# A change to a kernel

A Trainium2 kernel in Tile. Each change is traced through the code before it is run; then its result is given, and at the end why.

## The inputs

From the reference program:

~~~python
kernel_name = 'mk_flamingo_gated_d2_seqx_r8_8509d0'
~~~

The reference program's inputs, by name, type and shape:

~~~text
x: float32 [4, 512, 128]
ctx_1024: float32 [4, 77, 128]
itok_BxS_8_8191: int32 [4, 512]
itok_BxS2_1_8191: int32 [4, 77]
mask_BxSxS2_if1: int32 [4, 512, 77]
g_xattn: float32 [2]
g_ffn: float32 [2]
L0_xattn_Wq: float32 [128, 128]
L0_xattn_Wk: float32 [128, 128]
L0_xattn_Wv: float32 [128, 128]
L0_xattn_Wo: float32 [128, 128]
L0_xattn_bo: float32 [128]
L0_ffn_w_router: float32 [128, 8]
L0_ffn_w1: float32 [8, 128, 512]
L0_ffn_b1: float32 [8, 512]
L0_ffn_w2: float32 [8, 512, 128]
L0_ffn_b2: float32 [8, 128]
L1_xattn_W_q: float32 [128, 128]
L1_xattn_W_k: float32 [128, 128]
L1_xattn_W_v: float32 [128, 128]
L1_xattn_W_o: float32 [128, 128]
L1_ffn_gate_w: float32 [8, 128]
L1_ffn_w1: float32 [512, 8, 128]
L1_ffn_b1: float32 [8, 512]
L1_ffn_w2: float32 [128, 8, 512]
L1_ffn_b2: float32 [8, 128]
~~~

## The kernel

This version passes the check below.

~~~python
from contextlib import ExitStack
import concourse.bass as bass
import concourse.tile as tile
from concourse import mybir
from concourse._compat import with_exitstack
from concourse.masks import make_identity
F32 = mybir.dt.float32
I32 = mybir.dt.int32
BF16 = mybir.dt.bfloat16
AF = mybir.ActivationFunctionType
ALU = mybir.AluOpType
AX = mybir.AxisListType
P = 128
B, S, D = 4, 512, 128
KV = 77
H, HD = 16, 8
NT = S // P
E, F = 8, 512
NC = F // P
HB = 4
EPS = 1e-5
MASKED = -3e38
INV_SQRT_HD = 1.0 / (HD ** 0.5)
SLOPES = [(2.0 ** (-8.0 / H)) ** i for i in range(1, H + 1)]
CAP = B * S // 2
REGION = 2048
UNUSED = CAP
NFULL, NTAIL = 7, 9
MARKS = CAP // P
NBLK = NFULL + NTAIL
W2_AT, B1_AT, B2_AT = F, 2 * F, 2 * F + NC
WROW = 2 * F + NC + D
BIG = 1000.0
PAY = D + 2
SPARE = NFULL * 256 + NTAIL * P
@with_exitstack
def flamingo_kernel(ctx: ExitStack, tc: tile.TileContext, a: dict, out: bass.AP):
    nc = tc.nc
    PSUM = bass.MemoryType.PSUM
    ENG = mybir.EngineType
    const = ctx.enter_context(tc.tile_pool(name="const", bufs=1))
    wpool = ctx.enter_context(tc.tile_pool(name="weights", bufs=1))
    act = ctx.enter_context(tc.tile_pool(name="act", bufs=2))
    small = ctx.enter_context(tc.tile_pool(name="small", bufs=2))
    blk = ctx.enter_context(tc.tile_pool(name="blk", bufs=2))
    keep = ctx.enter_context(tc.tile_pool(name="keep", bufs=2))
    dram = ctx.enter_context(tc.tile_pool(name="dram", bufs=1, space=bass.MemoryType.DRAM))
    ps_mm = ctx.enter_context(tc.tile_pool(name="ps_mm", bufs=6, space=PSUM))
    ps_o = ctx.enter_context(tc.tile_pool(name="ps_o", bufs=1, space=PSUM))
    ctx.enter_context(tc.manual_schedule(engines={ENG.PE, ENG.Activation, ENG.DVE}))
    def bank():
        return ps_mm.tile([P, 512], F32, tag="mm", name="mm")
    def load(name, shape, src, dtype=F32, eng=None):
        t = wpool.tile(shape, dtype, tag=name, name=name)
        (eng or nc.sync).dma_start(out=t, in_=src)
        return t
    x_sb = [wpool.tile([P, NT, D], F32, tag=f"x{b}", name=f"x{b}") for b in range(B)]
    def load_x(b):
        nc.sync.dma_start(out=x_sb[b], in_=a["x"][b].rearrange("(t p) d -> p t d", p=P))
    load_x(0)
    ctxT = load("ctxT", [P, B * KV], a["ctxT"], eng=nc.scalar)
    W = [{}, {}]
    for l in range(2):
        W[l]["wk"] = load(f"wk{l}", [P, 2, D], a[f"wk{l}"], eng=nc.scalar)
        W[l]["wq"] = load(f"wq{l}", [P, 2, D], a[f"wq{l}"], eng=nc.scalar)
        if l == 0:
            wv = load("wv", [P, 2 * D], a["wv"], eng=nc.scalar)
            gates = wpool.tile([P, 4], F32, tag="gates", name="gates")
            nc.scalar.dma_start(out=gates[:, 0:2], in_=a["g_xattn"].partition_broadcast(P))
            nc.scalar.dma_start(out=gates[:, 2:4], in_=a["g_ffn"].partition_broadcast(P))
        W[l]["wo"] = load(f"wo{l}", [D, D], a[f"wo{l}"])
        W[l]["router"] = load(f"router{l}", [D, E], a[f"router{l}"])
        if l == 0:
            load_x(1)
            bo = wpool.tile([P, D], F32, tag="bo", name="bo")
            nc.sync.dma_start(out=bo, in_=a["bo"].partition_broadcast(P))
    load_x(2)
    load_x(3)
    qpos_i = load("qpos_i", [P, B * NT], a["qpos"], dtype=I32)
    kpos_i = wpool.tile([P, B * KV], I32, tag="kpos_i", name="kpos_i")
    nc.sync.dma_start(out=kpos_i, in_=a["kpos"].partition_broadcast(P))
    msk_i, mskT_i = [], []
    for b in range(B):
        msk_i.append(load(f"msk{b}", [P, NT, KV], a["mask"][b].rearrange("(t p) k -> p t k", p=P), dtype=I32))
        mskT_i.append(load(f"mskT{b}", [KV, S], a["maskT"][b], dtype=I32))
    ident = const.tile([P, P], F32, tag="ident", name="ident")
    make_identity(nc, ident)
    mhalf = const.tile([P, NT], F32, tag="mhalf", name="mhalf")
    nc.gpsimd.memset(mhalf, -0.5)
    def counted(name, shape, pattern, base=0, channel_multiplier=0, dtype=F32):
        t = const.tile(shape, dtype, tag=name, name=name)
        nc.gpsimd.iota(
            t, pattern=pattern, base=base, channel_multiplier=channel_multiplier,
            allow_small_or_imprecise_dtypes=True,
        )
        return t
    prow = counted("prow", [P, 1], [[0, 1]], channel_multiplier=1, dtype=I32)
    slot_i = const.tile([P, 2], I32, tag="slot_i", name="slot_i")
    nc.vector.tensor_scalar(slot_i[:, 0:1], prow, 15, None, ALU.bitwise_and)
    nc.vector.tensor_scalar(slot_i[:, 1:2], prow, 4, 1, ALU.arith_shift_right, ALU.bitwise_and)
    slot = const.tile([P, 2], F32, tag="slot", name="slot")
    nc.vector.tensor_copy(slot, slot_i)
    row_r = const.tile([P, 1], F32, tag="row_r", name="row_r")
    row_p = const.tile([P, 1], F32, tag="row_p", name="row_p")
    nc.vector.tensor_scalar(row_r, slot[:, 0:1], float(HD), None, ALU.is_equal)
    nc.vector.tensor_scalar(row_p, slot[:, 0:1], float(HD + 1), None, ALU.is_equal)
    base_slope = const.tile([P, 1], F32, tag="base_slope", name="base_slope")
    for g in range(HB):
        nc.vector.memset(base_slope[32 * g : 32 * g + 32, :], SLOPES[4 * g])
    k_scale, k_ones, k_slope = [], [], []
    for w in range(2):
        own = const.tile([P, 1], F32, tag=f"own{w}", name=f"own{w}")
        nc.vector.tensor_scalar(own, slot[:, 1:2], float(w), None, ALU.is_equal)
        t = const.tile([P, 1], F32, tag=f"k_scale{w}", name=f"k_scale{w}")
        nc.vector.tensor_scalar(t, own, INV_SQRT_HD, None, ALU.mult)
        k_scale.append(t)
        t = const.tile([P, 1], F32, tag=f"k_ones{w}", name=f"k_ones{w}")
        nc.vector.tensor_tensor(t, own, row_r, ALU.mult)
        k_ones.append(t)
        t = const.tile([P, 2], F32, tag=f"k_slope{w}", name=f"k_slope{w}")
        nc.vector.tensor_tensor(own, own, row_p, ALU.mult)
        nc.vector.tensor_tensor(own, own, base_slope, ALU.mult)
        for h in range(2):
            nc.vector.tensor_scalar(t[:, h : h + 1], own, SLOPES[2 * h + w] / SLOPES[0], None, ALU.mult)
        k_slope.append(t)
    ones_pat = const.tile([KV + 1, HB, 32], F32, tag="ones_pat", name="ones_pat")
    nc.vector.memset(ones_pat, 0.0)
    for j in range(HB):
        nc.vector.memset(ones_pat[:, j, j * HD : (j + 1) * HD], 1.0)
    eTs = []
    for i in range(8):
        t = const.tile([KV + 1, S], F32, tag=f"eT{i}", name=f"eT{i}")
        nc.gpsimd.memset(t[64 : KV + 1, :], 1.0)
        eTs.append(t)
    m_pads = []
    for i in range(2):
        t = const.tile([P, NT, 2, P], F32, tag=f"m_pad{i}", name=f"m_pad{i}")
        nc.gpsimd.memset(t, 0.0)
        m_pads.append(t)
    kbs = []
    for l in range(2):
        kbs.append(const.tile([P, 2, 2, B, KV], F32, tag=f"kb{l}", name=f"kb{l}"))
    def keys(l):
        for h in range(2):
            ps = bank()
            nc.tensor.matmul(ps[:, : B * KV], lhsT=W[l]["wk"][:, h, :], rhs=ctxT, start=True, stop=True)
            for w in range(2):
                kb = kbs[l][:, h, w].rearrange("p b k -> p (b k)")
                nc.scalar.activation(
                    kb, ps[:, : B * KV], AF.Identity, bias=k_ones[w][:, 0:1], scale=k_scale[w][:, 0:1]
                )
                if l == 1:
                    nc.vector.scalar_tensor_tensor(kb, kpos, k_slope[w][:, h : h + 1], kb, ALU.mult, ALU.add)
    vbs = [const.tile([KV, 2, HB, HB, 32], F32, tag=f"vb{b}", name=f"vb{b}") for b in range(B)]
    def values(b):
        vb = vbs[b]
        nc.gpsimd.memset(vb, 0.0)
        ps = bank()
        nc.tensor.matmul(ps[:KV, : 2 * D], lhsT=ctxT[:, b * KV : (b + 1) * KV], rhs=wv, start=True, stop=True)
        v = ps[:KV, : 2 * D].rearrange("k (lg j d) -> k lg j d", j=HB, d=HD)
        o = vb.rearrange("k l g j c -> k (l g) j c")
        for j in range(HB):
            nc.vector.tensor_copy(o[:, :, j, j * HD : (j + 1) * HD], v[:, :, j, :])
    class Norm:
        def __init__(self, b):
            self.x = x_sb[b]
        def stats(self):
            x = self.x
            mv = small.tile([P, NT, 2], F32, tag="mv", name="mv", bufs=3)
            for t in range(NT):
                st = small.tile([P, 6], F32, tag="st", name="st", bufs=3)
                nc.vector.bn_stats(st, x[:, t, :])
                nc.vector.bn_aggr(mv[:, t, :], st)
            self.rstd = small.tile([P, NT], F32, tag="rstd", name="rstd", bufs=3)
            nc.gpsimd.tensor_scalar(self.rstd, mv[:, :, 1], EPS, None, ALU.add)
            nc.gpsimd.tensor_tensor(self.rstd, self.rstd, mhalf, ALU.pow)
            self.mv = mv
        def shift(self):
            self.nmr = small.tile([P, NT], F32, tag="nmr", name="nmr", bufs=3)
            nc.vector.scalar_tensor_tensor(self.nmr, self.mv[:, :, 0], -1.0, self.rstd, ALU.mult, ALU.mult)
        def norm(self, xn):
            self.xn = xn
            for t in range(NT):
                nc.scalar.activation(
                    xn[:, t, :D], self.x[:, t, :], AF.Identity, bias=self.nmr[:, t : t + 1],
                    scale=self.rstd[:, t : t + 1],
                )
        def turned(self):
            self.ps = bank()
            for t in range(NT):
                nc.tensor.transpose(self.ps[:, t * P : (t + 1) * P], self.xn[:, t, :D], ident)
            self.xnT = act.tile([P, S], F32, tag="xnT", name="xnT", bufs=3)
            nc.scalar.copy(self.xnT, self.ps)
    class Attention:
        def __init__(self, l, b):
            self.l, self.b = l, b
            self.qa, self.eT, self.ps = {}, {}, None
        def stats(self):
            self.norm = Norm(self.b)
            self.norm.stats()
            if self.l == 1:
                b = self.b
                self.sq = small.tile([P, NT, 2, 8], F32, tag="sq", name="sq")
                nc.gpsimd.tensor_tensor(
                    self.sq.rearrange("p t a x -> p t (a x)"),
                    qpos[:, b * NT : (b + 1) * NT].unsqueeze(2).to_broadcast([P, NT, H]),
                    slopes.unsqueeze(1).to_broadcast([P, NT, H]),
                    ALU.mult,
                )
        def turn(self):
            self.norm.shift()
            self.norm.norm(act.tile([P, NT, D], F32, tag="xn", name="xn"))
            if self.l == 0:
                x = x_sb[self.b]
                nc.gpsimd.tensor_tensor(x, x, gbo.unsqueeze(1).to_broadcast([P, NT, D]), ALU.add)
        def turned(self):
            self.norm.turned()
        def query(self):
            self.q = []
            for h in range(2):
                ps = bank()
                nc.tensor.matmul(ps, lhsT=W[self.l]["wq"][:, h, :], rhs=self.norm.xnT, start=True, stop=True)
                q = act.tile([P, S], F32, tag=f"q{h}", name=f"q{h}")
                nc.scalar.activation(q, ps, AF.Identity, bias=row_p[:, 0:1])
                self.q.append(q)
            self.mx = small.tile([P, NT, 2, 8], F32, tag="mx", name="mx")
        def scores(self, t):
            l, b = self.l, self.b
            ps = [bank() for _ in range(HB)]
            view = [p[:, : 4 * KV].rearrange("p (a w k) -> p a w k", a=2, w=2) for p in ps]
            if l == 1:
                for g in range(HB):
                    nc.tensor.matmul(
                        ps[g][:, : 4 * KV],
                        lhsT=ident16,
                        rhs=msk[b][:, t, :].unsqueeze(1).to_broadcast([P, 4, KV]),
                        start=True,
                        stop=False,
                    )
            for h in range(2):
                for g in range(HB):
                    rows = slice(32 * g, 32 * g + 32)
                    nc.tensor.matmul(
                        view[g][:, h],
                        lhsT=self.q[h][rows, t * P : (t + 1) * P],
                        rhs=kbs[l][rows, h, :, b, :],
                        start=(l == 0),
                        stop=(l == 0 or h == 1),
                    )
            for g in range(HB):
                nc.vector.tensor_reduce(self.mx[:, t, :, 2 * g : 2 * g + 2], view[g], AX.X, ALU.max)
        def lower(self):
            pad = m_pads[(self.l * B + self.b) % 2]
            self.pad = pad
            to = pad.rearrange("p t a (x i) -> p (t a) x i", i=16)[:, :, :, HD]
            mx = self.mx.rearrange("p t a x -> p (t a) x")
            if self.l == 0:
                nc.vector.tensor_scalar(to, mx, -1.0, None, ALU.mult)
            else:
                sq = self.sq.rearrange("p t a x -> p (t a) x")
                nc.vector.tensor_tensor(mx, mx, sq, ALU.subtract)
                nc.vector.scalar_tensor_tensor(to, mx, -1.0, sq, ALU.mult, ALU.subtract)
        def lowered(self):
            for h in range(2):
                ps = bank()
                for t in range(NT):
                    nc.tensor.transpose(ps[:, t * P : (t + 1) * P], self.pad[:, t, h, :], ident)
                qa = act.tile([P, S], F32, tag=f"qa{h}", name=f"qa{h}")
                nc.vector.tensor_tensor(qa, ps, self.q[h], ALU.add)
                self.qa[h] = qa
        def exps(self, j):
            l, b, h, w = self.l, self.b, j // 2, j % 2
            ps = [bank() for _ in range(HB)]
            if l == 1:
                for g in range(HB):
                    nc.tensor.matmul(ps[g][:KV, :], lhsT=ident16[:KV, :KV], rhs=mskT[b], start=True, stop=False)
            for g in range(HB):
                rows = slice(32 * g, 32 * g + 32)
                nc.tensor.matmul(
                    ps[g][:KV, :], lhsT=kbs[l][rows, h, w, b, :], rhs=self.qa[h][rows, :],
                    start=(l == 0), stop=True,
                )
            self.eT[j] = [eTs[4 * (j % 2) + g] for g in range(HB)]
            for g in range(HB):
                nc.scalar.activation(self.eT[j][g][:KV, :], ps[g][:KV, :], AF.Exp)
        def sums(self, j):
            if j == 0:
                self.o = ps_o.tile([P, S], F32, tag="o", name="o")
            for g in range(HB):
                nc.tensor.matmul(
                    self.o[g * 32 : (g + 1) * 32, :], lhsT=vbs[self.b][:, self.l, g, j, :],
                    rhs=self.eT[j][g][:KV, :], start=(j == 0), stop=(j == HB - 1),
                )
        def dens(self, j):
            n = KV + self.l
            if j == 0:
                self.den = ps_o.tile([P, S], F32, tag="den", name="den")
            for g in range(HB):
                nc.tensor.matmul(
                    self.den[g * 32 : (g + 1) * 32, :], lhsT=ones_pat[:n, j, :],
                    rhs=self.eT[j][g][:n, :], start=(j == 0), stop=(j == HB - 1),
                )
        def den_out(self):
            self.den_sb = act.tile([P, S], F32, tag="den_sb", name="den_sb", bufs=1)
            nc.scalar.copy(self.den_sb, self.den)
            self.oT = act.tile([P, S], F32, tag="oT", name="oT", bufs=1)
            nc.scalar.copy(self.oT, self.o)
        def invert(self):
            ps = bank()
            for t in range(NT):
                ts = slice(t * P, (t + 1) * P)
                nc.tensor.transpose(ps[:, ts], self.den_sb[:, ts], ident)
            rden = small.tile([P, NT, H], F32, tag="rden", name="rden")
            nc.vector.reciprocal(rden, ps.rearrange("p (t h d) -> p t h d", t=NT, d=HD)[:, :, :, 0])
            self.rden = act.tile([P, NT * H, HD], F32, tag="rdens", name="rdens", bufs=1)
            nc.scalar.copy(self.rden, rden.rearrange("p t h -> p (t h)").unsqueeze(2).to_broadcast([P, NT * H, HD]))
        def ratio(self):
            ps = bank()
            for t in range(NT):
                ts = slice(t * P, (t + 1) * P)
                nc.tensor.transpose(ps[:, ts], self.rden[:, t * H : (t + 1) * H, :].rearrange("p h d -> p (h d)"), ident)
            nc.vector.tensor_tensor(self.oT, self.oT, ps, ALU.mult)
        def finish(self):
            x = x_sb[self.b]
            ps = bank()
            for t in range(NT):
                ts = slice(t * P, (t + 1) * P)
                nc.tensor.matmul(ps[:, ts], lhsT=self.oT[:, ts], rhs=W[self.l]["wo"], start=True, stop=True)
            xf = x.rearrange("p t d -> p (t d)")
            nc.vector.scalar_tensor_tensor(xf, ps, gates[:, self.l : self.l + 1], xf, ALU.mult, ALU.add)
    class Routing:
        def __init__(self, l, group):
            self.l, self.group = l, group
            self.carry = None
            self.scatters = []
        def stats(self, b):
            self.b = b
            self.norm = Norm(b)
            self.norm.stats()
        def turn(self):
            self.norm.shift()
            self.rows = act.tile([P, 2, NT, PAY], F32, tag="rows", name="rows", bufs=3)
            self.norm.norm(self.rows[:, 0])
            nc.gpsimd.tensor_copy(self.rows[:, 1, :, :D], self.rows[:, 0, :, :D])
            nc.gpsimd.tensor_copy(self.rows[:, :, :, D + 1], pair_at[:, self.b % 2])
        def turned(self):
            self.norm.turned()
        def logits(self):
            ps = bank()
            lg = ps[:, : NT * E].rearrange("p (t e) -> p t e", e=E)
            for t in range(NT):
                nc.tensor.matmul(
                    lg[:, t, :], lhsT=self.norm.xnT[:, t * P : (t + 1) * P], rhs=W[self.l]["router"],
                    start=True, stop=True,
                )
            p = self.sm("prob")
            r1 = self.sm("r1", (P, NT))
            nc.vector.tensor_reduce(r1, lg, AX.X, ALU.max)
            nc.vector.tensor_tensor(p, lg, self.wide(r1), ALU.subtract)
            nc.scalar.activation(p, p, AF.Exp)
            self.p = p
        def sm(self, name, shape=(P, NT, E)):
            return small.tile(list(shape), F32, tag=name, name=name, bufs=2)
        def wide(self, v):
            return v.unsqueeze(2).to_broadcast([P, NT, E])
        def choose(self):
            sm, wide, p = self.sm, self.wide, self.p
            rank_b = rank.unsqueeze(1).to_broadcast([P, NT, E])
            r2 = sm("r2", (P, NT))
            nc.vector.tensor_reduce(r2, p, AX.X, ALU.add)
            nc.vector.reciprocal(r2, r2)
            nc.vector.tensor_tensor(p, p, wide(r2), ALU.mult)
            gw = sm("gw", (P, 2, NT))
            pick = sm("pick", (P, 2, NT, E))
            self.pick = pick
            def first(q, n):
                m = gw[:, n, :]
                nc.vector.tensor_reduce(m, q, AX.X, ALU.max)
                s = sm(f"s{n}")
                nc.vector.tensor_tensor(s, q, wide(m), ALU.is_equal)
                nc.vector.tensor_tensor(s, s, rank_b, ALU.mult)
                c = sm(f"c{n}", (P, NT))
                nc.vector.tensor_reduce(c, s, AX.X, ALU.max)
                nc.vector.tensor_tensor(pick[:, n], s, wide(c), ALU.is_equal)
            first(p, 0)
            q = sm("q")
            nc.vector.scalar_tensor_tensor(q, pick[:, 0], -2.0, p, ALU.mult, ALU.add)
            first(q, 1)
            nc.vector.tensor_scalar(
                self.rows[:, :, :, D], gw, gates[:, 2 + self.l : 3 + self.l], None, ALU.mult
            )
        def count(self):
            sm, pick = self.sm, self.pick
            m = sm("m")
            nc.vector.tensor_tensor(m, pick[:, 0], pick[:, 1], ALU.add)
            before = sm("before", (P, NT + 1, E))
            if self.carry is None:
                nc.vector.memset(before[:, 0, :], 0.0)
            else:
                nc.vector.tensor_copy(before[:, 0, :], self.carry)
            for t in range(NT):
                nc.vector.tensor_tensor(before[:, t + 1, :], before[:, t, :], m[:, t, :], ALU.add)
            self.carry = before[:, NT, :]
            self.ps = bank()
            place = self.ps[:, : NT * E]
            nc.tensor.matmul(place, lhsT=upper, rhs=m.rearrange("p t e -> p (t e)"), start=True, stop=False)
            nc.tensor.matmul(
                place, lhsT=ones, rhs=before[:, :NT, :].rearrange("p t e -> p (t e)"), start=False, stop=True
            )
        def send(self):
            pl = self.sm("pl")
            nc.vector.tensor_tensor(
                pl, self.ps[:, : NT * E].rearrange("p (t e) -> p t e", e=E),
                region.unsqueeze(1).to_broadcast([P, NT, E]), ALU.add,
            )
            v = self.sm("v", (P, 2, NT, E))
            nc.vector.tensor_tensor(v, self.pick, pl.unsqueeze(1).to_broadcast([P, 2, NT, E]), ALU.mult)
            f = self.sm("f", (P, 2, NT))
            nc.vector.tensor_reduce(f, v, AX.X, ALU.add)
            to = small.tile([P, 2, NT], I32, tag="rows_to", name="rows_to", bufs=3)
            nc.vector.tensor_copy(to, f)
            self.left = [(self.rows, to, t, k) for t in range(NT) for k in range(2)]
        def scatter(self, n=2):
            for rows, to, t, k in self.left[:n]:
                i = nc.gpsimd.indirect_dma_start(
                    out=xgs[self.l][self.group][:, :],
                    out_offset=bass.IndirectOffsetOnAxis(ap=to[:, k, t : t + 1], axis=0),
                    in_=rows[:, k, t, :],
                    in_offset=None,
                )
                for other in self.scatters:
                    tc.declare_no_dep(i.ins, other.ins, reason="each pair has a row of its own")
                self.scatters.append(i)
            self.left = self.left[n:]
        def table(self):
            def sm(name, shape):
                return small.tile(list(shape), F32, tag=name, name=name, bufs=1)
            ps = bank()
            n = ps[:, :E]
            nc.tensor.matmul(n, lhsT=ones, rhs=self.carry, start=True, stop=True)
            over = sm("over", (P, E, MARKS))
            nc.vector.tensor_tensor(
                over, n.unsqueeze(2).to_broadcast([P, E, MARKS]), mark.unsqueeze(1).to_broadcast([P, E, MARKS]),
                ALU.is_gt,
            )
            o4 = over.rearrange("p e (i two) -> p e i two", two=2)
            ft = sm("ft", (P, 2, E))
            nc.vector.tensor_reduce(ft[:, 0, :], o4[:, :, :, 1], AX.X, ALU.add)
            nc.vector.tensor_reduce(ft[:, 1, :], o4[:, :, :, 0], AX.X, ALU.add)
            nc.vector.tensor_tensor(ft[:, 1, :], ft[:, 1, :], ft[:, 0, :], ALU.subtract)
            low = sm("low", (P, 2, E, E))
            for k in range(2):
                nc.vector.tensor_tensor(
                    low[:, k], ft[:, k, :].unsqueeze(1).to_broadcast([P, E, E]), below, ALU.mult
                )
            first = sm("first", (P, 2, E))
            nc.vector.tensor_reduce(first, low, AX.X, ALU.add)
            at = sm("at", (P, E, MARKS // 2))
            nc.vector.tensor_scalar(at, o4[:, :, :, 1], -BIG, BIG, ALU.mult, ALU.add)
            nc.vector.tensor_tensor(at, at, first[:, 0, :].unsqueeze(2).to_broadcast([P, E, MARKS // 2]), ALU.add)
            nc.vector.tensor_tensor(at, at, nth, ALU.add)
            hit = sm("hit", (P, (MARKS // 2 + 1) * E))
            nc.vector.scalar_tensor_tensor(
                hit[:, : MARKS // 2 * E], at.rearrange("p e i -> p (e i)"), full_no, full_row, ALU.is_equal, ALU.mult
            )
            tail = sm("tail", (P, E))
            nc.vector.tensor_scalar(tail, ft[:, 1, :], -BIG, BIG + NBLK - 1, ALU.mult, ALU.add)
            nc.vector.tensor_tensor(tail, tail, first[:, 1, :], ALU.subtract)
            row = sm("row", (P, E))
            nc.vector.scalar_tensor_tensor(row, ft[:, 0, :], 256.0, row_of[:, :, 0], ALU.mult, ALU.add)
            nc.vector.scalar_tensor_tensor(hit[:, MARKS // 2 * E :], tail, block_no, row, ALU.is_equal, ALU.mult)
            begin = sm("begin", (P, 1))
            nc.vector.tensor_reduce(begin, hit, AX.X, ALU.add)
            ps = bank()
            nc.tensor.transpose(ps[:1, :P], begin, ident)
            begins = small.tile([1, NBLK], I32, tag="begins", name="begins", bufs=1)
            nc.vector.tensor_scalar(begins, ps[:1, :NBLK], float(UNUSED), None, ALU.add)
            _, self.begins = nc.values_load_multi_w_load_instructions(
                begins, engines=(ENG.SP,), min_val=0, max_val=(E - 1) * REGION + CAP - P,
                skip_runtime_bounds_check_because="it is a block's first row, from a table of such rows",
            )
    class Blocks:
        def __init__(self, routing):
            self.r, self.l, self.group = routing, routing.l, routing.group
            self.w, self.x, self.xT, self.h = {}, {}, {}, {}
            self.scatters = []
        def size(self, i):
            return 2 if i < NFULL else 1
        def at(self, i):
            return 256 * i if i < NFULL else 256 * NFULL + P * (i - NFULL)
        def load_w(self, i):
            if i >= NBLK:
                return
            w = blk.tile([P, WROW], F32, tag="w", name="w", bufs=5)
            e = nc.s_assert_within(
                self.r.begins[i] >> 11, 0, E - 1,
                skip_runtime_bounds_check_because="a row lies in the region of an expert",
            )
            nc.sync.dma_start(out=w, in_=a[f"experts{self.l}"][bass.ds(e * P, P), :])
            self.w[i] = w
        def load_x(self, i):
            if i >= NBLK:
                return
            n = self.size(i)
            x = blk.tile([P, 2, PAY], F32, tag="xb", name="xb", bufs=6)
            nc.sync.dma_start(
                out=x[:, :n, :],
                in_=xgs[self.l][self.group][bass.ds(self.r.begins[i], n * P), :].rearrange("(s p) d -> p s d", p=P),
            )
            self.x[i] = x
        def turn(self, i):
            if i >= NBLK:
                return
            n, x = self.size(i), self.x[i]
            ps = bank()
            for s in range(n):
                nc.tensor.transpose(ps[:, s * P : (s + 1) * P], x[:, s, :D], ident)
            xT = blk.tile([P, 2 * P], F32, tag="xbT", name="xbT", bufs=2)
            nc.vector.tensor_copy(xT[:, : n * P], ps[:, : n * P])
            self.xT[i] = xT
        def up(self, i):
            if i >= NBLK:
                return
            n, w, xT = self.size(i) * P, self.w[i], self.xT.pop(i)
            h = blk.tile([P, NC, 2 * P], F32, tag="h", name="h", bufs=2)
            self.h[i] = h
            for half in range(2):
                ps = bank()
                for g in range(2):
                    c = 2 * half + g
                    nc.tensor.matmul(
                        ps[:, g * 256 : g * 256 + n], lhsT=w[:, c * P : (c + 1) * P], rhs=xT[:, :n],
                        start=True, stop=True,
                    )
                for g in range(2):
                    c = 2 * half + g
                    nc.scalar.activation(
                        h[:, c, :n], ps[:, g * 256 : g * 256 + n], AF.Gelu_apprx_tanh, bias=w[:, B1_AT + c : B1_AT + c + 1]
                    )
        def down(self, i):
            n, w, h, x = self.size(i), self.w.pop(i), self.h.pop(i), self.x.pop(i)
            y = bank()
            for s in range(n):
                for c in range(NC):
                    nc.tensor.matmul(
                        y[:, s * P : (s + 1) * P],
                        lhsT=h[:, c, s * P : (s + 1) * P],
                        rhs=w[:, W2_AT + c * P : W2_AT + (c + 1) * P],
                        start=(c == 0),
                        stop=(c == NC - 1),
                    )
            yb = blk.tile([P, 2, D], F32, tag="yb", name="yb", bufs=4)
            nc.vector.tensor_tensor(
                yb[:, :n, :],
                y[:, : n * P].rearrange("p (s d) -> p s d", s=n),
                w[:, B2_AT:].unsqueeze(1).to_broadcast([P, n, D]),
                ALU.add,
            )
            nc.vector.tensor_tensor(
                yb[:, :n, :], yb[:, :n, :], x[:, :n, D : D + 1].to_broadcast([P, n, D]), ALU.mult
            )
            to = blk.tile([P, 2], I32, tag="to", name="to", bufs=4)
            nc.vector.tensor_tensor(to[:, :n], x[:, :n, D + 1], spare[:, self.at(i) // P : self.at(i) // P + n], ALU.max)
            for s in range(n):
                k = nc.gpsimd.indirect_dma_start(
                    out=yks[self.l][self.group][:, :],
                    out_offset=bass.IndirectOffsetOnAxis(ap=to[:, s : s + 1], axis=0),
                    in_=yb[:, s, :],
                    in_offset=None,
                )
                for other in self.scatters:
                    tc.declare_no_dep(k.ins, other.ins, reason="each pair has a row of its own")
                self.scatters.append(k)
        def begin(self):
            for i in range(3):
                self.load_w(i)
            for i in range(4):
                self.load_x(i)
            self.turn(0)
            self.up(0)
            self.turn(1)
        def run(self, others):
            others = list(others)
            def other():
                if others:
                    others.pop(0)()
            for i in range(NBLK):
                self.load_w(i + 3)
                self.load_x(i + 4)
                self.up(i + 1)
                other()
                self.turn(i + 2)
                self.down(i)
                other()
            while others:
                other()
    def combine(l, b):
        x = x_sb[b]
        y = act.tile([P, 2, NT, D], F32, tag="y", name="y")
        for k in range(2):
            at = SPARE + k * CAP + b % 2 * S
            nc.sync.dma_start(out=y[:, k], in_=yks[l][b // 2][at : at + S, :].rearrange("(t p) d -> p t d", p=P))
        for k in range(2):
            nc.vector.tensor_tensor(x, x, y[:, k], ALU.add)
        if l == 1:
            nc.sync.dma_start(out=out[b].rearrange("(t p) d -> p t d", p=P), in_=x)
    at = [[Attention(l, b) for b in range(B)] for l in range(2)]
    at[0][0].stats()
    nc.scalar.activation(gates, gates, AF.Tanh)
    gbo = const.tile([P, D], F32, tag="gbo", name="gbo")
    nc.vector.tensor_scalar(gbo, bo, gates[:, 0:1], None, ALU.mult)
    keys(0)
    at[0][0].turn()
    at[0][0].turned()
    at[0][0].query()
    values(0)
    rank = const.tile([P, E], F32, tag="rank", name="rank")
    region = const.tile([P, E], F32, tag="region", name="region")
    below = const.tile([P, E, E], F32, tag="below", name="below")
    nc.gpsimd.memset(below, 0.0)
    for e in range(E):
        nc.gpsimd.memset(rank[:, e : e + 1], float(E - e))
        nc.gpsimd.memset(region[:, e : e + 1], float(REGION * e))
        if e:
            nc.gpsimd.memset(below[:, e, :e], 1.0)
    ones = const.tile([P, P], F32, tag="ones", name="ones")
    nc.gpsimd.memset(ones, 1.0)
    upper = const.tile([P, P], F32, tag="upper", name="upper")
    nc.gpsimd.affine_select(
        upper, ones, pattern=[[1, P]], compare_op=ALU.is_gt, fill=0.0, base=0, channel_multiplier=-1
    )
    mark = counted("mark", [P, MARKS], [[P, MARKS]])
    nth = counted("nth", [P, E, MARKS // 2], [[0, E], [1, MARKS // 2]])
    block_no = counted("block_no", [P, 1], [[0, 1]], channel_multiplier=1)
    row_of = counted("row_of", [P, E, MARKS // 2], [[REGION, E], [256, MARKS // 2]], base=-UNUSED)
    pair_at = counted(
        "pair_at", [P, 2, 2, NT], [[S, 2], [CAP, 2], [P, NT]], base=SPARE, channel_multiplier=1
    )
    spare = counted("spare", [P, SPARE // P], [[P, SPARE // P]], channel_multiplier=1)
    fill = const.tile([P, 2, CAP // P * PAY], F32, tag="fill", name="fill")
    nc.gpsimd.memset(fill, 0.0)
    xgs, yks = [], []
    for l in range(2):
        xgs.append([dram.tile([E * REGION, PAY], F32, tag=f"xg{l}{g}", name=f"xg{l}{g}") for g in range(2)])
        yks.append([dram.tile([SPARE + 2 * CAP, D], F32, tag=f"yk{l}{g}", name=f"yk{l}{g}") for g in range(2)])
    def clear(l, g):
        xg = xgs[l][g]
        for e in range(0, E, 2):
            nc.sync.dma_start(
                out=xg[e * REGION : (e + 2) * REGION, :].rearrange("(r q) d -> r (q d)", r=2)[:, : CAP * PAY].rearrange(
                    "r (p f) -> p r f", p=P
                ),
                in_=fill,
            )
        nc.sync.dma_start(
            out=xg[UNUSED : UNUSED + 256, :].rearrange("(p r) d -> p (r d)", p=P),
            in_=fill.rearrange("p r f -> p (r f)")[:, : 2 * PAY],
        )
    clear(0, 0)
    clear(0, 1)
    def block_table():
        odd_i = const.tile([P, 1], I32, tag="odd_i", name="odd_i")
        nc.gpsimd.iota(odd_i, pattern=[[0, 1]], base=NFULL, channel_multiplier=1)
        nc.vector.tensor_scalar(odd_i, odd_i, 1, None, ALU.bitwise_and)
        second = const.tile([P, 1], F32, tag="second", name="second")
        nc.vector.tensor_copy(second, odd_i)
        half_no = const.tile([P, 1], F32, tag="half_no", name="half_no")
        nc.vector.tensor_tensor(half_no, block_no, second, ALU.add)
        nc.vector.tensor_scalar(half_no, half_no, -0.5, 0.5 * NFULL, ALU.mult, ALU.add)
        late = const.tile([P, 1], F32, tag="late", name="late")
        nc.vector.tensor_scalar(late, block_no, float(NFULL), None, ALU.is_ge)
        full_no = const.tile([P, 1], F32, tag="full_no", name="full_no")
        nc.vector.tensor_tensor(full_no, half_no, late, ALU.mult)
        nc.vector.tensor_tensor(full_no, full_no, block_no, ALU.add)
        nc.vector.tensor_tensor(second, second, late, ALU.mult)
        nc.vector.tensor_scalar(second, second, float(P), None, ALU.mult)
        full_row = const.tile([P, E * MARKS // 2], F32, tag="full_row", name="full_row")
        nc.vector.tensor_scalar(full_row, row_of.rearrange("p e i -> p (e i)"), second, None, ALU.add)
        return full_no, full_row
    def second_layer():
        qpos = const.tile([P, B * NT], F32, tag="qpos", name="qpos")
        nc.gpsimd.tensor_copy(qpos, qpos_i)
        kpos = const.tile([P, B * KV], F32, tag="kpos", name="kpos")
        nc.gpsimd.tensor_copy(kpos, kpos_i)
        slopes = const.tile([P, H], F32, tag="slopes", name="slopes")
        for g in range(HB):
            for h in range(2):
                for w in range(2):
                    i = 8 * h + 2 * g + w
                    nc.gpsimd.memset(slopes[:, i : i + 1], SLOPES[4 * g + 2 * h + w])
        ident16 = const.tile([P, P], BF16, tag="ident16", name="ident16")
        nc.gpsimd.tensor_copy(ident16, ident)
        return qpos, kpos, slopes, ident16
    msk, mskT = [], []
    def mask(b):
        m = const.tile([P, NT, KV], BF16, tag=f"mb{b}", name=f"mb{b}")
        nc.gpsimd.tensor_scalar(m, msk_i[b], 0.0, MASKED, ALU.is_equal, ALU.mult)
        mT = const.tile([KV, S], BF16, tag=f"mbT{b}", name=f"mbT{b}")
        nc.gpsimd.tensor_scalar(mT, mskT_i[b], 0.0, MASKED, ALU.is_equal, ALU.mult)
        msk.append(m)
        mskT.append(mT)
    def first_scores(l):
        A = at[l]
        def stats(b):
            if l == 1:
                combine(0, b)
            A[b].stats()
        def pair(*f):
            return lambda: [g() for g in f]
        head = [lambda: stats(0), A[0].turn, A[0].turned, A[0].query] if l else []
        return head + [
            lambda: A[0].scores(0),
            lambda: (A[0].scores(1), stats(1)),
            lambda: (A[0].scores(2), A[1].turn()),
            lambda: (A[0].scores(3), A[1].turned()),
            lambda: (A[0].lower(), A[1].query()),
            A[0].lowered,
        ]
    for f in first_scores(0):
        f()
    for l in range(2):
        A = at[l]
        routings = [Routing(l, g) for g in range(2)]
        for b in range(B):
            more, rest, past = b + 1 < B, b + 2 < B, b > 0
            R = routings[(b - 1) // 2] if past else None
            late = routings[(b - 2) // 2] if b > 1 else None
            A[b].exps(0)
            if past:
                A[b - 1].invert()
            if more:
                A[b + 1].scores(0)
            if past:
                A[b - 1].ratio()
            if late:
                late.choose()
            A[b].exps(1)
            if past:
                A[b - 1].finish()
            A[b].sums(0)
            if more:
                A[b + 1].scores(1)
            A[b].dens(0)
            if past:
                R.stats(b - 1)
            if late:
                late.count()
                late.send()
                late.scatter(2)
            if l == 0:
                if more:
                    values(b + 1)
                mask(b)
            A[b].exps(2)
            if rest:
                if l == 1:
                    combine(0, b + 2)
                A[b + 2].stats()
            if past:
                R.turn()
            A[b].sums(1)
            if more:
                A[b + 1].scores(2)
            A[b].dens(1)
            if late:
                late.scatter(2)
                if b == 3:
                    late.table()
            A[b].exps(3)
            if past:
                R.turned()
            if rest:
                A[b + 2].turn()
            A[b].sums(2)
            if more:
                A[b + 1].scores(3)
            A[b].dens(2)
            if past:
                R.logits()
            if rest:
                A[b + 2].turned()
            if more:
                A[b + 1].lower()
            if late:
                late.scatter(2)
            A[b].sums(3)
            A[b].dens(3)
            A[b].den_out()
            if more:
                A[b + 1].lowered()
            if rest:
                A[b + 2].query()
            if late:
                late.scatter(2)
            if l == 0 and b == 0:
                full_no, full_row = block_table()
                qpos, kpos, slopes, ident16 = second_layer()
                clear(1, 0)
                clear(1, 1)
            if l == 0 and b == 1:
                keys(1)
        R = routings[1]
        blocks = [Blocks(r) for r in routings]
        blocks[0].begin()
        b = B - 1
        blocks[0].run([
            A[b].invert,
            A[b].ratio,
            A[b].finish,
            lambda: (R.choose(), R.count()),
            lambda: R.stats(b),
            lambda: (R.send(), R.scatter(8)),
            R.turn,
            R.turned,
            R.logits,
            R.choose,
            R.count,
            lambda: (R.table(), R.send(), R.scatter(8)),
        ])
        blocks[1].begin()
        blocks[1].run(first_scores(1) if l == 0 else [lambda: None] * 20 + [lambda: combine(1, 0), lambda: combine(1, 1)])
    for b in range(2, B):
        combine(1, b)
_OUT = ((B, S, D), "float32")
def _laid_out(i):
    import numpy as np
    def c(v):
        return np.ascontiguousarray(v)
    i = {k: np.asarray(v) for k, v in i.items()}
    a = {
        "x": c(i["x"]),
        "ctxT": c(i["ctx_1024"].reshape(B * KV, D).T),
        "qpos": c(i["itok_BxS_8_8191"].reshape(B * NT, P).T),
        "kpos": c(i["itok_BxS2_1_8191"].reshape(B * KV)),
        "mask": c(i["mask_BxSxS2_if1"]),
        "maskT": c(i["mask_BxSxS2_if1"].transpose(0, 2, 1)),
        "g_xattn": c(i["g_xattn"]),
        "g_ffn": c(i["g_ffn"]),
        "bo": c(i["L0_xattn_bo"]),
        "router0": c(i["L0_ffn_w_router"]),
        "router1": c(i["L1_ffn_gate_w"].T),
    }
    v = []
    for l, names in enumerate((("Wq", "Wk", "Wv", "Wo"), ("W_q", "W_k", "W_v", "W_o"))):
        q, k, w, o = (i[f"L{l}_xattn_{m}"].T for m in names)
        for n, m in (("wq", q), ("wk", k)):
            wide = np.zeros((D, 2, HB, 2, 16), np.float32)
            wide[..., :HD] = m.reshape(D, HB, 2, 2, HD).transpose(0, 2, 1, 3, 4)
            a[f"{n}{l}"] = wide.reshape(D, 2, D)
        a[f"wo{l}"] = c(o)
        v.append(w)
    a["wv"] = c(np.concatenate(v, 1))
    w1 = (i["L0_ffn_w1"], i["L1_ffn_w1"].transpose(1, 2, 0))
    w2 = (i["L0_ffn_w2"], i["L1_ffn_w2"].transpose(1, 2, 0))
    for l in range(2):
        rows = np.empty((E, P, WROW), np.float32)
        rows[:, :, :W2_AT] = w1[l]
        rows[:, :, W2_AT:B1_AT] = w2[l].reshape(E, NC, P, D).transpose(0, 2, 1, 3).reshape(E, P, NC * D)
        rows[:, :, B1_AT:B2_AT] = i[f"L{l}_ffn_b1"].reshape(E, NC, P).transpose(0, 2, 1)
        rows[:, :, B2_AT:] = i[f"L{l}_ffn_b2"][:, None, :]
        a[f"experts{l}"] = rows.reshape(E * P, WROW)
    return a
def kernel(**inputs):
    import concourse.bacc as bacc
    from concourse.bass_utils import run_bass_kernel_spmd
    nc = bacc.Bacc("TRN2", target_bir_lowering=False, num_devices=1)
    arrays, args = {}, {}
    for name, v in _laid_out(inputs).items():
        arrays[f"in_{name}"] = v
        args[name] = nc.dram_tensor(f"in_{name}", v.shape, mybir.dt.from_np(v.dtype), kind="ExternalInput").ap()
    out = nc.dram_tensor("out_0", _OUT[0], F32, kind="ExternalOutput").ap()
    with tile.TileContext(nc) as tc:
        flamingo_kernel(tc, args, out)
    r = run_bass_kernel_spmd(nc, [arrays], core_ids=[0])
    return r.results[0]["out_0"]
~~~

## The check

Each version is built for the chip and then run in the instruction-level simulator with its race detector on. The run must end, and the outputs must be finite and agree with the reference within bounds. A version can fail by a data race, a semaphore race, a deadlock, NaN or inf, wrong values, a read of memory that it has not written, or a refusal by the build. The simulator fills memory that was never written with NaN and refuses most reads of bytes that still belong to an earlier tile. Tile gives a tile its slot at its first write; tiles of one tag take their slots in the order in which the code first writes them, while other ready work may be reordered; a deadlock over slots is found when the kernel is built.

## Change 1, to the kernel above

~~~diff
--- before.py
+++ after.py
@@ -353,42 +353,43 @@
                     lg[:, t, :], lhsT=self.norm.xnT[:, t * P : (t + 1) * P], rhs=W[self.l]["router"],
                     start=True, stop=True,
                 )
-            p = self.sm("prob")
+            self.d = self.sm("d")
             r1 = self.sm("r1", (P, NT))
             nc.vector.tensor_reduce(r1, lg, AX.X, ALU.max)
-            nc.vector.tensor_tensor(p, lg, self.wide(r1), ALU.subtract)
-            nc.scalar.activation(p, p, AF.Exp)
-            self.p = p
+            nc.vector.tensor_tensor(self.d, lg, self.wide(r1), ALU.subtract)
+            self.p = self.sm("p")
+            nc.scalar.activation(self.p, self.d, AF.Exp)
         def sm(self, name, shape=(P, NT, E)):
             return small.tile(list(shape), F32, tag=name, name=name, bufs=2)
         def wide(self, v):
             return v.unsqueeze(2).to_broadcast([P, NT, E])
+        def first(self, q, n):
+            s, c = self.sm(f"s{n}"), self.sm(f"c{n}", (P, NT))
+            nc.vector.scalar_tensor_tensor(
+                s, q, 0.0, rank.unsqueeze(1).to_broadcast([P, NT, E]), ALU.is_ge, ALU.mult
+            )
+            nc.vector.tensor_reduce(c, s, AX.X, ALU.max)
+            nc.vector.tensor_tensor(self.pick[:, n], s, self.wide(c), ALU.is_equal)
         def choose(self):
-            sm, wide, p = self.sm, self.wide, self.p
-            rank_b = rank.unsqueeze(1).to_broadcast([P, NT, E])
+            sm = self.sm
+            self.pick = sm("pick", (P, 2, NT, E))
+            self.first(self.d, 0)
+            q, self.m1 = sm("q"), sm("m1", (P, NT))
+            nc.vector.scalar_tensor_tensor(q, self.pick[:, 0], MASKED, self.d, ALU.mult, ALU.add)
+            nc.vector.tensor_reduce(self.m1, q, AX.X, ALU.max)
+            self.e1 = sm("e1", (P, NT))
+            nc.scalar.activation(self.e1, self.m1, AF.Exp)
+            self.q = q
+        def choose_second(self):
+            sm, q = self.sm, self.q
+            nc.vector.tensor_tensor(q, q, self.wide(self.m1), ALU.subtract)
+            self.first(q, 1)
             r2 = sm("r2", (P, NT))
-            nc.vector.tensor_reduce(r2, p, AX.X, ALU.add)
+            nc.vector.tensor_reduce(r2, self.p, AX.X, ALU.add)
             nc.vector.reciprocal(r2, r2)
-            nc.vector.tensor_tensor(p, p, wide(r2), ALU.mult)
-            gw = sm("gw", (P, 2, NT))
-            pick = sm("pick", (P, 2, NT, E))
-            self.pick = pick
-            def first(q, n):
-                m = gw[:, n, :]
-                nc.vector.tensor_reduce(m, q, AX.X, ALU.max)
-                s = sm(f"s{n}")
-                nc.vector.tensor_tensor(s, q, wide(m), ALU.is_equal)
-                nc.vector.tensor_tensor(s, s, rank_b, ALU.mult)
-                c = sm(f"c{n}", (P, NT))
-                nc.vector.tensor_reduce(c, s, AX.X, ALU.max)
-                nc.vector.tensor_tensor(pick[:, n], s, wide(c), ALU.is_equal)
-            first(p, 0)
-            q = sm("q")
-            nc.vector.scalar_tensor_tensor(q, pick[:, 0], -2.0, p, ALU.mult, ALU.add)
-            first(q, 1)
-            nc.vector.tensor_scalar(
-                self.rows[:, :, :, D], gw, gates[:, 2 + self.l : 3 + self.l], None, ALU.mult
-            )
+            gate = gates[:, 2 + self.l : 3 + self.l]
+            nc.vector.tensor_scalar(self.rows[:, 0, :, D], r2, gate, None, ALU.mult)
+            nc.vector.scalar_tensor_tensor(self.rows[:, 1, :, D], self.e1, gate, r2, ALU.mult, ALU.mult)
         def count(self):
             sm, pick = self.sm, self.pick
             m = sm("m")
@@ -415,10 +416,9 @@
             )
             v = self.sm("v", (P, 2, NT, E))
             nc.vector.tensor_tensor(v, self.pick, pl.unsqueeze(1).to_broadcast([P, 2, NT, E]), ALU.mult)
-            f = self.sm("f", (P, 2, NT))
-            nc.vector.tensor_reduce(f, v, AX.X, ALU.add)
             to = small.tile([P, 2, NT], I32, tag="rows_to", name="rows_to", bufs=3)
-            nc.vector.tensor_copy(to, f)
+            with nc.allow_low_precision(reason="one whole number and zeros"):
+                nc.vector.tensor_reduce(to, v, AX.X, ALU.add)
             self.left = [(self.rows, to, t, k) for t in range(NT) for k in range(2)]
         def scatter(self, n=2):
             for rows, to, t, k in self.left[:n]:
@@ -601,7 +601,7 @@
             at = SPARE + k * CAP + b % 2 * S
             nc.sync.dma_start(out=y[:, k], in_=yks[l][b // 2][at : at + S, :].rearrange("(t p) d -> p t d", p=P))
         for k in range(2):
-            nc.vector.tensor_tensor(x, x, y[:, k], ALU.add)
+            (nc.gpsimd if l == 0 else nc.vector).tensor_tensor(x, x, y[:, k], ALU.add)
         if l == 1:
             nc.sync.dma_start(out=out[b].rearrange("(t p) d -> p t d", p=P), in_=x)
     at = [[Attention(l, b) for b in range(B)] for l in range(2)]
@@ -734,6 +734,8 @@
                 A[b - 1].ratio()
             if late:
                 late.choose()
+                if not more:
+                    late.choose_second()
             A[b].exps(1)
             if past:
                 A[b - 1].finish()
@@ -744,9 +746,12 @@
             if past:
                 R.stats(b - 1)
             if late:
-                late.count()
-                late.send()
-                late.scatter(2)
+                if more:
+                    late.choose_second()
+                else:
+                    late.count()
+                    late.send()
+                    late.scatter(8)
             if l == 0:
                 if more:
                     values(b + 1)
@@ -763,8 +768,9 @@
                 A[b + 1].scores(2)
             A[b].dens(1)
             if late:
-                late.scatter(2)
-                if b == 3:
+                if more:
+                    late.count()
+                else:
                     late.table()
             A[b].exps(3)
             if past:
@@ -781,8 +787,9 @@
                 A[b + 2].turned()
             if more:
                 A[b + 1].lower()
-            if late:
-                late.scatter(2)
+            if late and more:
+                late.send()
+                late.scatter(4)
             A[b].sums(3)
             A[b].dens(3)
             A[b].den_out()
@@ -791,7 +798,7 @@
             if rest:
                 A[b + 2].query()
             if late:
-                late.scatter(2)
+                late.scatter(4)
             if l == 0 and b == 0:
                 full_no, full_row = block_table()
                 qpos, kpos, slopes, ident16 = second_layer()
@@ -807,13 +814,15 @@
             A[b].invert,
             A[b].ratio,
             A[b].finish,
-            lambda: (R.choose(), R.count()),
-            lambda: R.stats(b),
-            lambda: (R.send(), R.scatter(8)),
+            R.choose,
+            R.choose_second,
+            lambda: (R.stats(b), R.count()),
+            R.send,
             R.turn,
-            R.turned,
-            R.logits,
+            lambda: (R.turned(), R.scatter(4)),
+            lambda: (R.logits(), R.scatter(4)),
             R.choose,
+            R.choose_second,
             R.count,
             lambda: (R.table(), R.send(), R.scatter(8)),
         ])
~~~

### Trace

1. The diff, hunk by hunk.
 - `logits`: writes `lg - r1` to a new tag "d" and the exp to a new tag "p"; the tag "prob" goes.
 - `first`, `choose`, `choose_second`: selection on logits, with new tags "m1" and "e1". The writes of `self.rows[..., D]` move to `choose_second`.
 - `send`: reduces straight into the I32 tile "rows_to"; tag "f" goes.
 - `combine`: the adds run on GpSimd for l == 0.
 - Main loop: `choose_second`, `count`, `send` and `scatter` are placed differently for b == 2 (`more`) and b == 3.
 - `run` list: more entries, with `count`, `send` and `scatter` split apart.

2. Values of the new selection. `d = lg - max` is 0 at the maximum and negative elsewhere, so `(q >= 0) * rank` keeps rank only at maxima. The max then picks the lowest tied expert, as before. With `pick[:, 0]` set, q is -3e38 plus d, which is finite in fp32. `m1` is the second maximum less the first, and `q - m1` is again 0 at the runner-up. The weights are exp(0)/sum = r2 and exp(m1)/sum = e1*r2. These match the old normalised probabilities times the gate, so the arithmetic closes.

3. Operands. In `choose_second`, `self.rows[:, 0, :, D]`, `r2`, `self.e1` and `self.rows[:, 1, :, D]` are all [P, 4]; `gate` is a [P, 1] scalar. In `first`, s, q and the broadcast rank are all [P, 4, 8]. The reduction in `send` takes [P, 2, 4, 8] to [P, 2, 4]. It sums one whole number and zeros in fp32, and its conversion to I32 sits inside `allow_low_precision`. The largest value is under 7*2048 + 1024, which is exact. The GpSimd add in `combine` touches x and y, both in SBUF, which that engine may access. These lines give the build no reason to refuse.

4. PSUM across the longer life of `self.ps`. At b == 2, `count` takes one bank after `dens(1)`, and `send` reads it only after `exps(3)`, `turned`, `scores(3)`, `logits` and the other `turned`. Can six "mm" banks jam? With count's bank held, five remain. `exps(3)` needs four and frees them through ACT exps. `turned` needs one, freed by a ScalarE copy. `scores(3)` needs four, freed by DVE reductions that precede `send`. None of these releases depends on `send`. Slots come at first write from whatever is free, so five banks serve.

5. Tag lives. "d" and "p" have two buffers. At b == 2, `logits` writes batch 1's d and p after `choose_second` has consumed batch 0's. `self.pick` is replaced only by the next `choose`, at b == 3, after the b == 2 `send`. So `send` sees batch 0's pick, and `self.ps` is batch 0's too, since `Routing.turned` writes `self.norm.ps`, a different attribute.

6. Which `self.rows` does `send` capture at b == 2? There `R = routings[(b - 1) // 2]` is `routings[0]`, and `late = routings[(b - 2) // 2]` is also `routings[0]`: one object. The code runs:
 - b == 1: `R.turn()` makes batch 0's rows, call them rows0.
 - b == 2: `late.choose()`, then `R.stats(1)`, then `late.choose_second()`. The last writes column D = 128 of rows0, which is correct.
 - b == 2: `R.turn()` executes `self.rows = act.tile([P, 2, NT, PAY], ...)`, so `self.rows` is now rows1, for batch 1.
 - then `late.count()`, `R.turned()`, `R.logits()`.
 - then `late.send()` executes `self.left = [(self.rows, to, t, k) ...]`, with rows1.
 In the old code `late.send()` stood before `R.turn()` in the same iteration, so it captured rows0. The new order pairs batch 0's destinations with batch 1's rows.

7. What has rows1 been given by then? `norm` writes `xn[:, t, :D]` of half 0, columns 0..127. GpSimd copies `[:, 1, :, :D]` and writes column D + 1 = 129 in both halves. Column 128 is written only by `choose_second`. For batch 1 that call comes at b == 3 (`if not more: late.choose_second()`), later in the code than the b == 2 scatters.

8. What do the scatters read? `late.scatter(4)` twice at b == 2 issues eight indirect DMAs with `in_=rows[:, k, t, :]`, 130 columns, column 128 included. "rows" has `bufs=3`, and rows1 is only the second tile of the tag, so its slot has no earlier tile. Could reordering put batch 1's write of column 128 first? That write follows the scatters in the code and overwrites bytes they read, so it must wait for them. The read therefore meets never-written bytes on every schedule.

9. Consequences downstream. Those bytes go to `xgs[0][0]` as the gate weight, and `down` multiplies yb by `x[:, :n, D : D + 1]`, giving NaN. The destination column 129 holds batch 1's pair numbers, so batch 0's pair rows in `yks[0][0]` are never written, yet `combine(0, 0)` reads them. Both lie after step 8's read.

10. Remaining places. At b == 3, R is `routings[1]` and late is `routings[0]`, so `R.turn()` does not touch late's rows. `send` there captures rows1, by now complete. In the `run` list, `R.send` precedes `R.turn` for batch 2, and `self.left` holds the tile reference through the later `scatter(4)` calls. The last `send` follows the last `choose_second`, with no turn between. Those orders hold. The x add on GpSimd is ordered by tile dependencies.

11. Weighing. One certain fault stands: `late.send()` after `R.turn()` on the same object at b == 2, l == 0. The first thing met should be the scatter's read of unwritten column 128. NaN in expert rows and output is the later face of the same fault, and could be what is reported if a DMA carries such bytes unchecked. The forecast is a read of never-written memory.

Verdict before the run: it reads memory that it has not written, or goes out of bounds (chance of passing: 2 in 100).

### Result

The version read memory that it had not written, or went out of bounds.

~~~text
RuntimeError: Attempt to read data for sbuf tensor rows_1162 (id: 184) accessed memory that's partially uninitialized
~~~

## Trying a fix

Step 6 found it: `send` captures batch 1's tile. The message's `rows_1162` (id: 184) is a "rows" tile, "partially uninitialized" in column D = 128 by steps 7 and 8. The tile must be remembered in `choose_second`, before `R.turn()` rebinds `self.rows`.

~~~diff
--- before.py
+++ after.py
@@ -388,4 +388,5 @@
             nc.vector.tensor_reduce(r2, self.p, AX.X, ALU.add)
             nc.vector.reciprocal(r2, r2)
+            self.chosen = self.rows
             gate = gates[:, 2 + self.l : 3 + self.l]
             nc.vector.tensor_scalar(self.rows[:, 0, :, D], r2, gate, None, ALU.mult)
@@ -420,5 +421,5 @@
             with nc.allow_low_precision(reason="one whole number and zeros"):
                 nc.vector.tensor_reduce(to, v, AX.X, ALU.add)
-            self.left = [(self.rows, to, t, k) for t in range(NT) for k in range(2)]
+            self.left = [(self.chosen, to, t, k) for t in range(NT) for k in range(2)]
         def scatter(self, n=2):
             for rows, to, t, k in self.left[:n]:
~~~

Each `send` now pairs its places with the tile whose column 128 the preceding `choose_second` wrote. At b == 2 that is batch 0's tile; elsewhere it equals `self.rows`. It stays in use while batch 1's is written, two of three "rows" buffers, and batch 3 takes the first slot after those scatters. No space is added. The remaining risk is a fault hidden behind this read, in the count bank's longer life or in the new selection. Chance of passing: 90 in 100.

The patched version passed the check.

The patched version passed, so the tile taken in `choose_second` closes the read, and nothing wrong hid behind it that the check can see; it was not run on a chip. It cures the fault and gives up no overlap and no line of the change: `send` stays after `R.turn()`. `choose` would serve as well for `self.chosen = self.rows`, since it too precedes `R.turn()`. No run tested the other hunks alone.

## Why change 1 failed

The rule is that `self.rows` is looked up when `send` runs, not when the choice is made; it comes from the code. In the starting kernel `late.send()` stood before `R.turn()`, so the lookup still found batch 0's tile.

A chip would give wrong results (not run): batch 1's rows would go to batch 0's places with stale gate bytes, and batch 0's pairs would never reach `yks`.

The trace in hindsight. The forecast was right. Step 6 decided it, and steps 7 and 8 followed it to the unwritten column. Step 11 names l == 0 alone, but the loop makes the same calls at b == 2 of the second layer; the patch sits in the class and covers both.

Step 4 has a false detail: it lists "`logits` and the other `turned`" between `count` and `send` at b == 2. `A[b + 2].turned()` needs `rest`, which is 2 + 2 < 4, false, so `R.turned()` alone runs there. One bank user fewer leaves the conclusion standing.

The patched version keeps the same bank order, GpSimd adds and I32 reduction, so the build and the simulator accept together the places that steps 3, 4 and 10 closed. The downstream NaN of step 9 was not reached.

To carry over. When a stage that reads an object's attribute is moved later, list every method called on that same object in between, under each alias and for each trip, and check whether one rebinds the attribute to a new tile.
